# A change to a kernel

A Trainium2 kernel in Tile for eight cores. Each change is traced through the code before it is run; then its result is given, and at the end why.

## The inputs

From the reference program:

~~~python
kernel_name = 'mk_seq_preln_d1_jaxref_r4_6215c9'
~~~

The reference program's inputs, by name, type and shape, before any split over the cores:

~~~text
L0_attn_x: bfloat16 [8, 1024, 256]
L0_attn_in_proj_w: bfloat16 [1024, 256]
L0_attn_conv_w: bfloat16 [512, 512, 4]
L0_attn_conv_b: bfloat16 [512]
L0_attn_dt_w: bfloat16 [512, 512]
L0_attn_dt_b: bfloat16 [512]
L0_attn_A_log: bfloat16 [512, 16]
L0_attn_D: bfloat16 [512]
L0_attn_B_w: bfloat16 [16, 512]
L0_attn_C_w: bfloat16 [16, 512]
L0_attn_out_w: bfloat16 [256, 512]
L0_ffn_gate_w: bfloat16 [8, 256]
L0_ffn_w_gate: bfloat16 [8, 256, 352]
L0_ffn_w_up: bfloat16 [8, 256, 352]
L0_ffn_w_down: bfloat16 [8, 352, 256]
L0_ffn_sw_gate: bfloat16 [256, 352]
L0_ffn_sw_up: bfloat16 [256, 352]
L0_ffn_sw_down: bfloat16 [352, 256]
L0_ffn_shared_gate_w: bfloat16 [1, 256]
~~~

## The kernel

This version passes the check below.

~~~python
from contextlib import ExitStack, nullcontext
from concourse import mybir
from concourse.masks import make_identity
OP = mybir.AluOpType
ACT = mybir.ActivationFunctionType
BF = mybir.dt.bfloat16
F32 = mybir.dt.float32
C8 = ("core_a", "core_b", "hbm")
GROUPS = [list(range(8))]
T, DM, DI, NS = 1024, 256, 512, 16
SIZES = (384, 384, 256)
STARTS = (0, 384, 768)
NCH = len(SIZES)
LM = max(SIZES)
E, I = 8, 352
ITS = [(0, 128), (128, 128), (256, 96)]
EPS_A, EPS_B = 1.078125, 9.275972843170166e-07
EXPM5 = 0.006737946999085467
def input_shard_spec():
    return {"L0_attn_x": (C8, None, None)}
def kernel(tc, ins, outs):
    nc = tc.nc
    V, S, G, PE, SP = nc.vector, nc.scalar, nc.gpsimd, nc.tensor, nc.sync
    g = {k.split("_", 1)[1]: v for k, v in ins.items()}
    x_d = g["attn_x"]
    with ExitStack() as st:
        const = st.enter_context(tc.sbuf_pool(name="const", bufs=1))
        chk = st.enter_context(tc.sbuf_pool(name="chk", bufs=2))
        ring = st.enter_context(tc.sbuf_pool(name="ring", bufs=4))
        wk = st.enter_context(tc.sbuf_pool(name="wk", bufs=2))
        sm = st.enter_context(tc.sbuf_pool(name="sm", bufs=2))
        ident = const.tile([128, 128], BF, name="ident")
        make_identity(nc, ident[:])
        load_cm = tc.sbuf_pool(name="load", bufs=1)
        load = load_cm.__enter__()
        ps0_cm = tc.psum_pool(name="ps0", bufs=8)
        ps0 = ps0_cm.__enter__()
        def pst(shape, dt=F32):
            return ps0.tile(list(shape), dt, name="ps0_t", tag="ps0_t")
        cw = []
        for a in range(4):
            t = load.tile([128, DI * 4], BF, name=f"cw{a}")
            cw.append(t)
        xs = const.tile([128, 8, DM], BF, name="xs")
        def ld_cw(a):
            SP.dma_start(out=cw[a][:], in_=g["attn_conv_w"][a * 128:(a + 1) * 128, :, :].rearrange("o i k -> o (i k)"))
        ld_cw(0)
        SP.dma_start(out=xs[:], in_=x_d[0, :, :].rearrange("(a p) c -> p a c", p=128))
        for a in range(1, 4):
            ld_cw(a)
        ipx = load.tile([128, 4, DM], BF, name="ipx")
        SP.dma_start(out=ipx[:], in_=g["attn_in_proj_w"][0:DI, :].rearrange("(a p) c -> p a c", p=128))
        bcw = load.tile([32, DI], BF, name="bcw")
        SP.dma_start(out=bcw[0:16, :], in_=g["attn_B_w"][:, :])
        SP.dma_start(out=bcw[16:32, :], in_=g["attn_C_w"][:, :])
        dtw = load.tile([128, 4, DI], BF, name="dtw")
        SP.dma_start(out=dtw[:], in_=g["attn_dt_w"][:, :].rearrange("(a p) i -> p a i", p=128))
        alog = load.tile([128, 4, NS], BF, name="alog")
        S.dma_start(out=alog[:], in_=g["attn_A_log"][:, :].rearrange("(a p) n -> p a n", p=128))
        small = load.tile([128, 3, 4], BF, name="small")
        with nc.allow_non_contiguous_dma("per-channel vectors"):
            for k, nm in enumerate(("attn_conv_b", "attn_dt_b", "attn_D")):
                S.dma_start(out=small[:, k, :], in_=g[nm][:].rearrange("(a p) -> p a", p=128))
        ipz = load.tile([128, 4, DM], BF, name="ipz")
        SP.dma_start(out=ipz[:], in_=g["attn_in_proj_w"][DI:2 * DI, :].rearrange("(a p) c -> p a c", p=128))
        ow = load.tile([128, 2, DI], BF, name="ow")
        SP.dma_start(out=ow[:], in_=g["attn_out_w"][:, :].rearrange("(a p) i -> p a i", p=128))
        gw = load.tile([9, DM], BF, name="gw")
        SP.dma_start(out=gw[0:8, :], in_=g["ffn_gate_w"][:, :])
        SP.dma_start(out=gw[8:9, :], in_=g["ffn_shared_gate_w"][:, :])
        mhalf = const.tile([128, 8], F32, name="mhalf")
        V.memset(mhalf[:], -0.5)
        zer = const.tile([1, 512], BF, name="zer")
        V.memset(zer[:], 0.0)
        NBM = LM // 64
        duT = [const.tile([65, NBM, 4, 128], BF, name=f"duT{i}") for i in range(2)]
        Bd = [const.tile([65, NBM, NS, 64], BF, name=f"Bd{i}") for i in range(2)]
        eps = const.tile([1, 2, 512], BF, name="eps")
        V.memset(eps[:, 0, :], EPS_A)
        V.memset(eps[:, 1, :], EPS_B)
        for i in range(2):
            S.dma_start(out=duT[i][64:65, :, :, :].rearrange("p a b c -> p (a b c)").rearrange("p (x y) -> p x y", y=512),
                        in_=eps[:, 0, :].unsqueeze(1).to_broadcast([1, NBM, 512]))
            S.dma_start(out=Bd[i][64:65, :, :, :].rearrange("p a b c -> p (a b c)").rearrange("p (x y) -> p x y", y=512),
                        in_=eps[:, 1, :].unsqueeze(1).to_broadcast([1, 2 * NBM, 512]))
        xnT = const.tile([128, 2, 3 + T], BF, name="xnT")
        V.memset(xnT[:, :, 0:3], 0.0)
        hl = const.tile([128, 4, NS], BF, name="hl")
        zs = const.tile([128, 4, T], BF, name="zs")
        last_act = [None]
        def act(*args, **kw):
            with tc.issue_after(last_act[0]) if last_act[0] is not None else nullcontext():
                i = S.activation(*args, **kw)
            last_act[0] = i.ins if hasattr(i, "ins") else i
        def ln_stats(mv, src):
            stt = sm.tile([128, 6], F32, name="stt")
            V.bn_stats(stt[:], src)
            V.bn_aggr(mv, stt[:])
        def ln_rstd(mv, n):
            rs = sm.tile([128, n], F32, name="rs", padded_shape=[128, 4])
            ve = sm.tile([128, n], F32, name="ve", padded_shape=[128, 4])
            V.tensor_scalar(ve[:], mv[:, 0:n, 1], 1e-5, None, OP.add)
            G.tensor_tensor(rs[:], ve[:], mhalf[:, 0:n], OP.pow)
            return rs
        def ln1(lo, hi, pst):
            mv = sm.tile([128, 4, 2], F32, name="mv")
            for tt in range(lo, hi):
                ln_stats(mv[:, tt - lo, :], xs[:, tt, :])
            rs = ln_rstd(mv, hi - lo)
            for tt in range(lo, hi):
                xn = wk.tile([128, DM], BF, name="xn")
                V.tensor_scalar(xn[:], xs[:, tt, :], mv[:, tt - lo, 0:1], rs[:, tt - lo:tt - lo + 1], OP.subtract, OP.mult)
                pt = pst((128, 2, 128), BF)
                for cc_ in range(2):
                    PE.transpose(pt[:, cc_, :], xn[:, cc_ * 128:(cc_ + 1) * 128], ident[:])
                a = tt * 128 + 3
                S.copy(xnT[:, :, a:a + 128], pt[:])
        cwT = load.tile([128, 4, 4, DI], BF, name="cwT")
        wcv = const.tile([128, 8, DI], BF, name="wcv")
        ln1(0, 3, pst)
        for k in range(4):
            for ib in range(4):
                p0 = pst((128, DI), BF)
                for a in range(4):
                    PE.transpose(p0[:, a * 128:(a + 1) * 128],
                                 cw[a][:].rearrange("o (i k) -> o i k", k=4)[:, ib * 128:(ib + 1) * 128, k], ident[:])
                if (k * 4 + ib) % 2:
                    V.tensor_copy(cwT[:, k, ib, :], p0[:])
                else:
                    S.copy(cwT[:, k, ib, :], p0[:])
        for k in range(4):
            for c in range(2):
                p1 = pst((128, DI))
                for ib in range(4):
                    PE.matmul(p1[:], lhsT=ipx[:, ib, c * 128:(c + 1) * 128], rhs=cwT[:, k, ib, :], start=(ib == 0), stop=(ib == 3))
                if c:
                    V.tensor_copy(wcv[:, c * 4 + k, :], p1[:])
                else:
                    S.copy(wcv[:, c * 4 + k, :], p1[:])
        bcT = const.tile([128, 4, 32], BF, name="bcT")
        p5 = pst((128, 4, 32), BF)
        for ib in range(4):
            PE.transpose(p5[:, ib, :], bcw[:, ib * 128:(ib + 1) * 128], ident[0:32, 0:32])
        V.tensor_copy(bcT[:], p5[:])
        dtT = const.tile([128, 4, DI], BF, name="dtT")
        for ib in range(4):
            p2 = pst((128, DI), BF)
            for a in range(4):
                PE.transpose(p2[:, a * 128:(a + 1) * 128], dtw[:, a, ib * 128:(ib + 1) * 128], ident[:])
            V.tensor_copy(dtT[:, ib, :], p2[:])
        smf = const.tile([128, 3, 4], F32, name="smf")
        V.tensor_copy(smf[:], small[:])
        hdtb = const.tile([128, 4], F32, name="hdtb")
        V.tensor_scalar(hdtb[:], smf[:, 1, :], 0.5, None, OP.mult)
        An = const.tile([128, 4, NS], F32, name="An")
        act(An[:], alog[:], ACT.Exp)
        V.tensor_scalar(An[:], An[:], -1.0, None, OP.mult)
        dD = const.tile([128, 4, 128], BF, name="dD")
        for a in range(4):
            V.tensor_scalar(dD[:, a, :], ident[:], smf[:, 2, a:a + 1], None, OP.mult)
        zT = const.tile([128, 2, DI], BF, name="zT")
        owT = const.tile([128, 4, DM], BF, name="owT")
        gT = const.tile([128, 2, 9], BF, name="gT")
        def late_consts():
            for c in range(2):
                p4 = ps((128, 4, 128), BF)
                for a in range(4):
                    PE.transpose(p4[:, a, :], ipz[:, a, c * 128:(c + 1) * 128], ident[:])
                S.copy(zT[:, c, :], p4[:].rearrange("p a b -> p (a b)"))
            for ib in range(4):
                p4 = ps((128, 2, 128), BF)
                for a in range(2):
                    PE.transpose(p4[:, a, :], ow[:, a, ib * 128:(ib + 1) * 128], ident[:])
                S.copy(owT[:, ib, :], p4[:].rearrange("p a b -> p (a b)"))
            p6 = ps((128, 2, 16), BF)
            for c in range(2):
                PE.transpose(p6[:, c, 0:9], gw[:, c * 128:(c + 1) * 128], ident[0:9, 0:9])
            S.copy(gT[:], p6[:, :, 0:9])
        ps0_cm.__exit__(None, None, None)
        psw = st.enter_context(tc.psum_pool(name="psw", bufs=3, reuse_waits="tile"))
        psb = st.enter_context(tc.psum_pool(name="psb", bufs=2, reuse_waits="tile"))
        psy = st.enter_context(tc.psum_pool(name="psy", bufs=1, reuse_waits="tile"))
        pso = st.enter_context(tc.psum_pool(name="pso", bufs=1, reuse_waits="tile"))
        c_d = nc.dram_tensor("c_scr", [NCH, 16, LM], BF)
        w_d = nc.dram_tensor("w_scr", [NCH, 9, LM], BF)
        def ps(shape, dt=F32):
            return psw.tile(list(shape), dt, name="psw_t", tag="psw_t")
        chunks = [dict() for _ in range(NCH)]
        def phase_a(c):
            d = chunks[c]
            t0, L = STARTS[c], SIZES[c]
            NB = L // 64
            u = chk.tile([128, 4, L], BF, name="u", padded_shape=[128, 4, LM])
            for o in range(4):
                pu = ps((128, L))
                n = 0
                for k in range(4):
                    for cc_ in range(2):
                        PE.matmul(pu[:], lhsT=wcv[:, cc_ * 4 + k, o * 128:(o + 1) * 128], rhs=xnT[:, cc_, t0 + k:t0 + k + L],
                                  start=(n == 0), stop=(n == 7))
                        n += 1
                S.activation(u[:, o, :], pu[:], ACT.Identity, bias=smf[:, 0, o:o + 1])
                yield
            pb = ps((16, L))
            for k in range(4):
                PE.matmul(pb[:], lhsT=bcT[:, k, 16:32], rhs=u[:, k, :], start=(k == 0), stop=(k == 3))
            bcs = wk.tile([16, L], BF, name="bcs", padded_shape=[16, LM])
            S.copy(bcs[:], pb[:])
            SP.dma_start(out=c_d[c, :, 0:L], in_=bcs[:])
            Cb = []
            for q in range(4):
                b = chk.tile([128, 4, L], BF, name=f"cb{q}", padded_shape=[128, 4, LM])
                SP.dma_start(out=b[:], in_=c_d[c, q * 4:q * 4 + 4, 0:L].unsqueeze(0).to_broadcast([128, 4, L]))
                Cb.append(b)
            pbt = ps((64, NB, NS))
            for tb in range(NB):
                for k in range(4):
                    PE.matmul(pbt[:, tb, :], lhsT=u[:, k, tb * 64:(tb + 1) * 64], rhs=bcT[:, k, 0:16], start=(k == 0), stop=(k == 3))
            btk = wk.tile([64, NB, NS], BF, name="btk", padded_shape=[64, NBM, NS])
            V.tensor_copy(btk[:], pbt[:])
            bd = Bd[c % 2]
            yield
            dt = chk.tile([128, 4, L], F32, name="dt", padded_shape=[128, 4, LM])
            dT = duT[c % 2]
            yg = chk.tile([128, 4, L], BF, name="yg", bufs=1, padded_shape=[128, 4, LM])
            d.update(u=u, Cb=Cb, dt=dt, bd=bd, dT=dT, yg=yg)
            def mk_bd(q, eng):
                eng.tensor_tensor(bd[0:64, 0:NB, q * 4:q * 4 + 4, :],
                                  btk[:, :, q * 4:q * 4 + 4].unsqueeze(3).to_broadcast([64, NB, 4, 64]),
                                  ident[0:64, 0:64].unsqueeze(1).unsqueeze(1).to_broadcast([64, NB, 4, 64]), OP.mult)
            for o in range(4):
                pd = ps((128, L))
                for k in range(4):
                    PE.matmul(pd[:], lhsT=dtT[:, k, o * 128:(o + 1) * 128], rhs=u[:, k, :], start=(k == 0), stop=(k == 3))
                th = wk.tile([128, L], F32, name="th", padded_shape=[128, LM])
                S.activation(th[:], pd[:], ACT.Tanh, bias=hdtb[:, o:o + 1], scale=0.5)
                V.tensor_scalar(th[:], th[:], 0.5, 0.5, OP.mult, OP.add)
                V.tensor_scalar(dt[:, o, :], th[:], 1e-4, 1.0, OP.max, OP.min)
                du = wk.tile([128, L], BF, name="du", padded_shape=[128, LM])
                V.tensor_tensor(du[:], dt[:, o, :], u[:, o, :], OP.mult)
                pd = ps((64, NB, 128), BF)
                for tb in range(NB):
                    PE.transpose(pd[:, tb, :], du[:, tb * 64:(tb + 1) * 64], ident[:])
                S.copy(dT[0:64, 0:NB, o, :], pd[:])
                mk_bd(o, V if c == 0 and o < 2 else G)
                yield
        def zgate(lo, hi):
            for o in range(4):
                pz = ps((128, hi - lo))
                for cc_ in range(2):
                    PE.matmul(pz[:], lhsT=zT[:, cc_, o * 128:(o + 1) * 128], rhs=xnT[:, cc_, 3 + lo:3 + hi],
                              start=(cc_ == 0), stop=(cc_ == 1))
                act(zs[:, o, lo:hi], pz[:], ACT.Silu)
        a_t, py_t = {}, {}
        def exps(k):
            c, m = divmod(k, 8)
            if c >= NCH:
                return
            o, q = divmod(m, 2)
            L = SIZES[c]
            a = ring.tile([128, 8, L], BF, name="a", bufs=3, padded_shape=[128, 8, LM])
            for j in range(8):
                act(a[:, j, :], chunks[c]["dt"][:, o, :], ACT.Exp, scale=An[:, o, q * 8 + j:q * 8 + j + 1])
            V.tensor_scalar(a[:], a[:], EXPM5, None, OP.max)
            a_t[k] = a
        def scan_group(c, o, q):
            d = chunks[c]
            L = SIZES[c]
            NB = L // 64
            if q == 0:
                py_t[0] = psy.tile([128, L], F32, name="py", padded_shape=[128, 512])
                PE.matmul(py_t[0][:], lhsT=dD[:, o, :], rhs=d["u"][:, o, :], start=True, stop=False)
            py = py_t[0]
            h = ring.tile([128, 4, L], BF, name="h", bufs=4, padded_shape=[128, 4, LM])
            a = a_t[c * 8 + o * 2 + q // 2]
            for j in range(4):
                n = q * 4 + j
                pb = psb.tile([128, L], F32, name="pb", padded_shape=[128, 512])
                for tb in range(NB):
                    PE.matmul(pb[:, tb * 64:(tb + 1) * 64], lhsT=d["dT"][:, tb, o, :], rhs=d["bd"][:, tb, n, :],
                              start=True, stop=True)
                V.tensor_tensor_scan(h[:, j, :], a[:, n % 8, :], pb[:],
                                     0.0 if c == 0 else hl[:, o, n:n + 1], op0=OP.mult, op1=OP.add)
            if c < NCH - 1:
                V.tensor_copy(hl[:, o, q * 4:q * 4 + 4], h[:, :, L - 1])
            G.tensor_tensor(h[:], h[:], d["Cb"][q][:], OP.mult)
            for j in range(4):
                PE.matmul(py[:], lhsT=ident[:], rhs=h[:, j, :], start=False, stop=(q == 3 and j == 3))
            if q == 3:
                V.tensor_tensor(d["yg"][:, o, :], py[:], zs[:, o, STARTS[c]:STARTS[c] + L], OP.mult)
        def scan(c, extra, nx):
            done = 0
            for k in range(16):
                if k % 2 == 0:
                    exps(c * 8 + k // 2 + 2)
                scan_group(c, k // 4, k % 4)
                want = (k + 1) * nx // 16 if c else (k + 1) * nx // 11
                while done < want:
                    next(extra, None)
                    done += 1
            for _ in extra:
                pass
        def moe(c):
            d = chunks[c]
            L = SIZES[c]
            TT, T0 = L // 128, STARTS[c] // 128
            last = c == NCH - 1
            x1 = bc.tile([128, TT, DM], F32, name="x1", padded_shape=[128, LM // 128, DM])
            x2T = bc.tile([128, 2, L], BF, name="x2T", padded_shape=[128, 2, LM])
            wT = bc.tile([9, L], BF, name="wT", padded_shape=[9, LM])
            mv = sm.tile([128, 4, 2], F32, name="mv")
            for tt in range(TT):
                po = ps((128, DM))
                for k in range(4):
                    PE.matmul(po[:], lhsT=d["yg"][:, k, tt * 128:(tt + 1) * 128], rhs=owT[:, k, :],
                              start=(k == 0), stop=(k == 3))
                V.tensor_tensor(x1[:, tt, :], po[:], xs[:, T0 + tt, :], OP.add)
                ln_stats(mv[:, tt, :], x1[:, tt, :])
                yield
            rs = ln_rstd(mv, TT)
            for tt in range(TT):
                x2 = wk.tile([128, DM], BF, name="x2")
                V.tensor_scalar(x2[:], x1[:, tt, :], mv[:, tt, 0:1], rs[:, tt:tt + 1], OP.subtract, OP.mult)
                pt = ps((128, 2, 128), BF)
                for cc_ in range(2):
                    PE.transpose(pt[:, cc_, :], x2[:, cc_ * 128:(cc_ + 1) * 128], ident[:])
                S.copy(x2T[:, :, tt * 128:(tt + 1) * 128], pt[:])
                yield
            pl = ps((128, TT, 9))
            for tt in range(TT):
                for cc_ in range(2):
                    PE.matmul(pl[:, tt, :], lhsT=x2T[:, cc_, tt * 128:(tt + 1) * 128], rhs=gT[:, cc_, :],
                              start=(cc_ == 0), stop=(cc_ == 1))
            lg = sm.tile([128, TT, 9], F32, name="lg", padded_shape=[128, 4, 9])
            V.tensor_copy(lg[:], pl[:])
            m8 = sm.tile([128, TT, 8], F32, name="m8", padded_shape=[128, 4, 8])
            for tt in range(TT):
                V.max(m8[:, tt, :], lg[:, tt, 0:8])
            lm = sm.tile([128, TT, 8], F32, name="lm", padded_shape=[128, 4, 8])
            V.tensor_tensor(lm[:], lg[:, :, 0:8], m8[:, :, 0:1].to_broadcast([128, TT, 8]), OP.subtract)
            act(lm[:], lm[:], ACT.Exp)
            we = sm.tile([128, TT, 8], F32, name="we", padded_shape=[128, 4, 8])
            V.tensor_tensor(we[:], lg[:, :, 0:8], m8[:, :, 1:2].to_broadcast([128, TT, 8]), OP.is_ge)
            V.tensor_tensor(we[:], we[:], lm[:], OP.mult)
            su = sm.tile([128, TT], F32, name="su", padded_shape=[128, 4])
            V.tensor_reduce(su[:], we[:], mybir.AxisListType.X, OP.add)
            V.reciprocal(su[:], su[:])
            w9 = sm.tile([128, TT, 9], BF, name="w9", padded_shape=[128, 4, 9])
            V.tensor_tensor(w9[:, :, 0:8], we[:], su[:].unsqueeze(2).to_broadcast([128, TT, 8]), OP.mult)
            sg = sm.tile([128, TT], F32, name="sg", padded_shape=[128, 4])
            S.activation(sg[:], lg[:, :, 8], ACT.Tanh, scale=0.5)
            V.tensor_scalar(w9[:, :, 8], sg[:], 0.5, 0.5, OP.mult, OP.add)
            pw = ps((9, TT, 128), BF)
            for tt in range(TT):
                PE.transpose(pw[:, tt, :], w9[:, tt, :], ident[:])
            S.copy(wT[:], pw[:].rearrange("p a b -> p (a b)"))
            SP.dma_start(out=w_d[c, :, 0:L], in_=wT[:])
            wb = bc.tile([128, 9, L], BF, name="wb", padded_shape=[128, 9, LM])
            SP.dma_start(out=wb[:], in_=w_d[c, :, 0:L].unsqueeze(0).to_broadcast([128, 9, L]))
            pos = pso.tile([128, 4, DM], F32, name="pos")
            for i in range((TT + 1) // 2):
                PE.matmul(pos[:, 2 * i:2 * i + 2, :], lhsT=zer[:, 0:128], rhs=zer[:].rearrange("p (a b) -> p a b", a=2),
                          start=True, stop=False, skip_group_check=True)
            yield
            for e0 in range(0, 9, 3):
                sl, wts = {}, {}
                for e in range(e0, e0 + 3):
                    wg = bc.tile([128, 2, I], BF, name="wg", bufs=3)
                    wu = bc.tile([128, 2, I], BF, name="wu", bufs=4)
                    wd = bc.tile([128, 3, DM], BF, name="wd", bufs=4)
                    sg_, su_, sd_ = ((g["ffn_w_gate"][e, :, :], g["ffn_w_up"][e, :, :], g["ffn_w_down"][e, :, :]) if e < 8 else
                                     (g["ffn_sw_gate"][:, :], g["ffn_sw_up"][:, :], g["ffn_sw_down"][:, :]))
                    SP.dma_start(out=wg[:], in_=sg_.rearrange("(c p) i -> p c i", p=128))
                    SP.dma_start(out=wu[:], in_=su_.rearrange("(c p) i -> p c i", p=128))
                    SP.dma_start(out=wd[:, 0:2, :], in_=sd_[0:256, :].rearrange("(k p) h -> p k h", p=128))
                    SP.dma_start(out=wd[0:96, 2, :], in_=sd_[256:352, :])
                    wts[e] = (wu, wd)
                    for it, (o, sz) in enumerate(ITS):
                        pg = ps((128, L))
                        for cc_ in range(2):
                            PE.matmul(pg[0:sz, :], lhsT=wg[:, cc_, o:o + sz], rhs=x2T[:, cc_, :], start=(cc_ == 0), stop=(cc_ == 1))
                        sl[e, it] = bc.tile([128, L], BF, name="sl", bufs=10, padded_shape=[128, LM])
                        act(sl[e, it][0:sz, :], pg[0:sz, :], ACT.Silu)
                yield
                for e in range(e0, e0 + 3):
                    wu, wd = wts[e]
                    xe = bc.tile([128, 2, L], BF, name="xe", bufs=2, padded_shape=[128, 2, LM])
                    V.tensor_tensor(xe[:], x2T[:], wb[:, e, :].unsqueeze(1).to_broadcast([128, 2, L]), OP.mult)
                    for it, (o, sz) in enumerate(ITS):
                        pu = ps((128, L))
                        for cc_ in range(2):
                            PE.matmul(pu[0:sz, :], lhsT=wu[:, cc_, o:o + sz], rhs=xe[:, cc_, :], start=(cc_ == 0), stop=(cc_ == 1))
                        av = bc.tile([128, L], BF, name="av", bufs=2, padded_shape=[128, LM])
                        V.tensor_tensor(av[0:sz, :], sl[e, it][0:sz, :], pu[0:sz, :], OP.mult)
                        for tt in range(TT):
                            PE.matmul(pos[:, tt, :], lhsT=av[0:sz, tt * 128:(tt + 1) * 128], rhs=wd[0:sz, it, :],
                                      start=False, stop=(e == 8 and it == 2), skip_group_check=True)
                        yield
            fin = bc.tile([128, TT, DM], BF, name="fin", padded_shape=[128, LM // 128, DM])
            d["fin"] = fin
            for tt in range(TT):
                V.tensor_tensor(fin[:, tt, :], pos[:, tt, :], x1[:, tt, :], OP.add)
        def send(c):
            TT = SIZES[c] // 128
            for i0 in range(0, TT, 2):
                ix = range(i0, min(TT, i0 + 2))
                got = [bc.tile([128, 8, DM], BF, name="got", bufs=2) for _ in ix]
                with tc.collective(replica_groups=GROUPS, shared_outs=[t_[:] for t_ in got], sems=len(got)) as cc:
                    ks = [cc.remote_dma_broadcast_einops(t_[:], chunks[c]["fin"][:, i, :], remote_sem=sem, repeat="R p f -> S p R f")
                          for t_, i, sem in zip(got, ix, cc.sems)]
                    for t_, k, sem in zip(got, ks, cc.sems):
                        cc.wait_inc(sem, k, acquire=[t_[:]])
                for t_, i in zip(got, ix):
                    t0 = STARTS[c] + i * 128
                    SP.dma_start(out=outs[0][:, t0:t0 + 128, :].rearrange("r p f -> p r f"), in_=t_[:])
        def seq(*gens):
            for x in gens:
                yield from x
        def zstep(lo, hi):
            zgate(lo, (lo + hi) // 2)
            zgate((lo + hi) // 2, hi)
            yield
        for _ in phase_a(0):
            pass
        exps(0)
        exps(1)
        late_consts()
        ln1(3, 6, ps)
        ln1(6, 8, ps)
        load_cm.__exit__(None, None, None)
        bc = st.enter_context(tc.sbuf_pool(name="bc", bufs=1, reuse_waits="tile"))
        zgate(0, SIZES[0])
        scan(0, seq(phase_a(1), zstep(384, 1024)), 11)
        scan(1, seq(phase_a(2), moe(0)), 47)
        send(0)
        scan(2, moe(1), 37)
        send(1)
        for _ in moe(2):
            pass
        send(2)
~~~

## The check

Each version is built for the chip and then run in the instruction-level simulator with its race detector on. The run must end, and the outputs must be finite and agree with the reference within bounds. A version can fail by a data race, a semaphore race, a deadlock, NaN or inf, wrong values, a read of memory that it has not written, or a refusal by the build. The simulator fills memory that was never written with NaN and refuses most reads of bytes that still belong to an earlier tile. Tile gives a tile its slot at its first write; tiles of one tag take their slots in the order in which the code first writes them, while other ready work may be reordered; a deadlock over slots is found when the kernel is built.

## Change 1, to the kernel above

~~~diff
--- before.py
+++ after.py
@@ -263,29 +263,39 @@
                 act(a[:, j, :], chunks[c]["dt"][:, o, :], ACT.Exp, scale=An[:, o, q * 8 + j:q * 8 + j + 1])
             V.tensor_scalar(a[:], a[:], EXPM5, None, OP.max)
             a_t[k] = a
+        def raw(i):
+            return i.ins if hasattr(i, "ins") else i
+        h_t, last_b = {}, [None]
         def scan_group(c, o, q):
             d = chunks[c]
             L = SIZES[c]
             NB = L // 64
-            if q == 0:
-                py_t[0] = psy.tile([128, L], F32, name="py", padded_shape=[128, 512])
-                PE.matmul(py_t[0][:], lhsT=dD[:, o, :], rhs=d["u"][:, o, :], start=True, stop=False)
-            py = py_t[0]
-            h = ring.tile([128, 4, L], BF, name="h", bufs=4, padded_shape=[128, 4, LM])
+            h = ring.tile([128, 4, L], BF, name="h", bufs=5, padded_shape=[128, 4, LM])
             a = a_t[c * 8 + o * 2 + q // 2]
             for j in range(4):
                 n = q * 4 + j
-                pb = psb.tile([128, L], F32, name="pb", padded_shape=[128, 512])
-                for tb in range(NB):
-                    PE.matmul(pb[:, tb * 64:(tb + 1) * 64], lhsT=d["dT"][:, tb, o, :], rhs=d["bd"][:, tb, n, :],
-                              start=True, stop=True)
+                with tc.high_priority(offset=400):
+                    pb = psb.tile([128, L], F32, name="pb", padded_shape=[128, 512])
+                    for tb in range(NB):
+                        last_b[0] = raw(PE.matmul(pb[:, tb * 64:(tb + 1) * 64], lhsT=d["dT"][:, tb, o, :], rhs=d["bd"][:, tb, n, :],
+                                                  start=True, stop=True))
                 V.tensor_tensor_scan(h[:, j, :], a[:, n % 8, :], pb[:],
                                      0.0 if c == 0 else hl[:, o, n:n + 1], op0=OP.mult, op1=OP.add)
             if c < NCH - 1:
                 V.tensor_copy(hl[:, o, q * 4:q * 4 + 4], h[:, :, L - 1])
             G.tensor_tensor(h[:], h[:], d["Cb"][q][:], OP.mult)
-            for j in range(4):
-                PE.matmul(py[:], lhsT=ident[:], rhs=h[:, j, :], start=False, stop=(q == 3 and j == 3))
+            h_t[c, o, q] = h
+        def y_group(c, o, q):
+            d = chunks[c]
+            L = SIZES[c]
+            h = h_t.pop((c, o, q))
+            with tc.issue_after(last_b[0]):
+                if q == 0:
+                    py_t[0] = psy.tile([128, L], F32, name="py", padded_shape=[128, 512])
+                    PE.matmul(py_t[0][:], lhsT=dD[:, o, :], rhs=d["u"][:, o, :], start=True, stop=False)
+                py = py_t[0]
+                for j in range(4):
+                    PE.matmul(py[:], lhsT=ident[:], rhs=h[:, j, :], start=False, stop=(q == 3 and j == 3))
             if q == 3:
                 V.tensor_tensor(d["yg"][:, o, :], py[:], zs[:, o, STARTS[c]:STARTS[c] + L], OP.mult)
         def scan(c, extra, nx):
@@ -294,6 +304,12 @@
                 if k % 2 == 0:
                     exps(c * 8 + k // 2 + 2)
                 scan_group(c, k // 4, k % 4)
+                g_ = c * 16 + k - 2
+                if g_ >= 0:
+                    y_group(g_ // 16, g_ % 16 // 4, g_ % 4)
+                if c == NCH - 1 and k == 15:
+                    y_group(c, 3, 2)
+                    y_group(c, 3, 3)
                 want = (k + 1) * nx // 16 if c else (k + 1) * nx // 11
                 while done < want:
                     next(extra, None)
~~~

### Trace

1. The diff, in order.
 - `raw`, `h_t` and `last_b` are Python bookkeeping.
 - `h` in `ring` goes from `bufs=4` to `bufs=5`.
 - The `dD` matmul that opens `py` leaves `scan_group`.
 - The `pb` matmuls go under `tc.high_priority(offset=400)`, and the last is kept in `last_b[0]`.
 - The identity matmuls into `py` move to `y_group`, behind `tc.issue_after(last_b[0])`; the `yg` write moves to `y_group` too, outside that block.
 - `scan` calls `y_group` for group `c * 16 + k - 2`, two groups late. Only the last chunk drains its two remaining groups.

2. Space for the fifth `h`. A slot is 4 x 384 x 2 = 3072 bytes per partition. Does it still fit? The kernel is densely packed, so the bytes are added.
 - `const`: ident 256, xs 4096, mhalf 32, zer 1024, duT 12288, Bd 24576, eps 2048, xnT 4108, hl 128, zs 8192, wcv 8192, bcT 256, dtT 4096, smf 48, hdtb 16, An 256, dD 1024, zT 2048, owT 2048, gT 36. Sum 74768.
 - `chk`: u 6144, four cb 24576, dt 12288, yg 3072. Sum 46080.
 - `ring`: a 3 x 6144 = 18432; h before 12288, after 15360.
 - `wk`, two buffers: (512 + 768 + 192 + 1536 + 768 + 512) x 2 = 8576.
 - `sm`, two buffers: (24 + 16 + 16 + 32 + 144 + 128 + 128 + 128 + 16 + 72 + 16) x 2 = 1440.

3. The last region is shared in time by `load` and `bc`.
 - `load`: cw 16384, ipx 2048, bcw 1024, dtw 4096, alog 128, small 24, ipz 2048, ow 2048, gw 512, cwT 16384. Sum 44696.
 - `bc`: x1 3072, x2T 1536, wT 768, wb 6912, wg 4224, wu 5632, wd 6144, sl 7680, xe 3072, av 1536, fin 1536, got 8192. Sum 50304, the larger one.
 - Before: 74768 + 46080 + 30720 + 8576 + 1440 + 50304 = 211888. After: 214960.
 - Rounding small tiles up to 32 bytes adds about 300 bytes to both.

4. The limit. The Trainium skill's SBUF page gives 224 KiB active per partition, about 208 KiB (212992 bytes) after the 16 KiB descriptor scratch. The old total lies about 800 bytes under that with rounding; the new one lies about 2 KiB over. `bc` is opened with all of the other SBUF pools except `load` still live, so nothing is freed for it. On this figure the `bc` pool cannot be placed. The one soft point is the word "about" in the limit.

5. Slots of `h`. Group g's slot is that of g-5, last read in `y_group(g-5)`, which is traced during group g-3. Its `issue_after` edge is to the last `pb` matmul of g-3. That matmul needs scans of g-3 only, which need the slot of g-8. The chain runs backwards only, so no cycle arises.

6. `psy` has one buffer. `py` of row o+1 opens in `y_group(c, o+1, 0)`, after the `yg` multiply of row o was traced. The accumulation flags keep their sequence: `dD` with `start=True`, then sixteen identity matmuls, the last with `stop`. `psw`, `psb` and `pos` keep separate tiles. Moving the opening matmul does not split a group.

7. Lifetime of `u`. Does `phase_a(2)` overwrite `u` of chunk 0 before a late read? `y_group(0,3,0)` reads it at c=0, k=14, and chunk 2's `u` is written from c=1, k=0. The late groups 14 and 15 have q of 2 and 3 and do not read `u`. Closed by `if q == 0:`.

8. `yg`, chunk 0 to `moe(0)`. At c=1, k=0 runs group 14, at k=1 group 15, which writes `yg` row 3 of chunk 0. Extra steps wanted at k=0..3 are 47//16 = 2, 5, 8, 11. `phase_a(2)` yields 4 + 1 + 4 = 9 times, so `moe(0)` begins on step 10, at k=3. All four rows are written by then. Chunk 1's `yg` is first written in group 19, at k=5; `moe(0)` has made its three `po` reads by step 12, at k=4. This boundary holds.

9. `yg`, chunk 1 to `moe(1)`. `scan(2, moe(1), 37)` has no `phase_a` in front. At c=2, k=0: `scan_group(2,0,0)`, then g_ = 30, so `y_group(1,3,2)`. Then want = 37 // 16 = 2, so two steps of `moe(1)` run. Their matmuls take `lhsT=d["yg"][:, k, tt * 128:(tt + 1) * 128]` for k in 0..3, row 3 included. Row 3 of chunk 1 is written only by `y_group(1,3,3)`, called at c=2, k=1. The reads for tt=0 and tt=1 come first in the code, so the dependency becomes write-after-read. The single `yg` slot holds chunk 0's bytes there. This is a read of another tile's data, certain on every schedule.

10. Engines and operands. The matmuls, the vector multiply and the Pool multiply keep their operands and memories; only their place changes. `last_b[0]` is set before the first `y_group`, since `scan_group` runs first. The final drain at c=2, k=15 covers groups 45 (in-loop), 46 and 47, so `moe(2)` reads complete rows.

11. Weighing. Two faults stand. The early read of `yg` row 3 in step 9 is certain once the kernel runs. The space overflow of step 4 is met earlier, while pools are placed, and misses by about 2 KiB against the stated 208 KiB. The forecast is a refusal by the build for lack of SBUF space; if the true limit is slightly larger, the read of a foreign tile follows.

Verdict before the run: the build refuses it (chance of passing: 3 in 100).

### Result

The version was refused by the build.

~~~text
ValueError: Not enough space for pool "bc" with 49.125 kb per partition, max_allocated=0 in MemoryType.SB. There was 46.75 kb per partition left
Pool allocated at kernel.py:488
~~~

## Trying a fix

Steps 2 to 4 found it: the fifth `h` slot adds 3072 bytes, so `bc` needs 49.125 kb where 46.75 kb is left, 2432 bytes short. Dead space elsewhere must supply that, keeping `bufs=5`. Step 9's early `yg` read needs mending too.

~~~diff
--- before.py
+++ after.py
@@ -76,5 +76,5 @@
         duT = [const.tile([65, NBM, 4, 128], BF, name=f"duT{i}") for i in range(2)]
         Bd = [const.tile([65, NBM, NS, 64], BF, name=f"Bd{i}") for i in range(2)]
-        eps = const.tile([1, 2, 512], BF, name="eps")
+        eps = load.tile([1, 2, 512], BF, name="eps")
         V.memset(eps[:, 0, :], EPS_A)
         V.memset(eps[:, 1, :], EPS_B)
@@ -109,5 +109,5 @@
             rs = ln_rstd(mv, hi - lo)
             for tt in range(lo, hi):
-                xn = wk.tile([128, DM], BF, name="xn")
+                xn = wk.tile([128, DM], BF, name="xn", tag="xn")
                 V.tensor_scalar(xn[:], xs[:, tt, :], mv[:, tt - lo, 0:1], rs[:, tt - lo:tt - lo + 1], OP.subtract, OP.mult)
                 pt = pst((128, 2, 128), BF)
@@ -312,4 +312,6 @@
                     y_group(c, 3, 3)
                 want = (k + 1) * nx // 16 if c else (k + 1) * nx // 11
+                if c == NCH - 1 and k == 0:
+                    want = 0
                 while done < want:
                     next(extra, None)
@@ -336,5 +338,5 @@
             rs = ln_rstd(mv, TT)
             for tt in range(TT):
-                x2 = wk.tile([128, DM], BF, name="x2")
+                x2 = wk.tile([128, DM], BF, name="x2", tag="xn")
                 V.tensor_scalar(x2[:], x1[:, tt, :], mv[:, tt, 0:1], rs[:, tt:tt + 1], OP.subtract, OP.mult)
                 pt = ps((128, 2, 128), BF)
~~~

Moving `eps` to `load` frees 2048 bytes of `const`; one tag for `xn` and `x2` frees 1024. That leaves 49.75 kb for `bc`, 640 bytes to spare, and `load` stays smaller than `bc`. With `want = 0` at k=0 of the last chunk, `moe(1)` starts after `y_group(1, 3, 3)`. The remaining risk is the scheduling of `issue_after` with `high_priority`, which no run has yet reached; the slot chains all run backwards. Chance of passing: 85 in 100.

The patched version passed the check.

The run confirms that the version fits and passes the check; the patched version was not run on a chip. The patch cures the shortage for the check and keeps the fifth `h` slot. It moves the two `moe(1)` steps of the last chunk's first group to its second group, where `want` is 4; the guard's need rests on the code, since no run tested it alone. `bufs=4` for `h` would also free enough space, at the price of the fifth slot.

## Why change 1 failed

All pools that are live when the last one opens must fit one partition's budget together; the refusal shows this, and the SBUF page of the Trainium skill gives that budget as about 208 KiB. Before the change, the four `h` slots left `bc` 640 bytes to spare.

A read traced before the write that should feed it is not ordered behind that write. Before the change, `scan_group` wrote all four rows of chunk 1's `yg` before `moe(1)` began.

On a chip. The build refuses this version, so no program exists and nothing reaches a chip.

The trace in hindsight. The forecast was right: steps 2 to 4 decided it. Step 4's "about 800 bytes under" is 640 by the message, so some 160 bytes either lie outside the listed tiles or are missing from the 208 KiB figure; the overrun, put at about 2 KiB, is 2432 bytes. The doubt over the word "about" in the limit is settled: the true budget does not admit the version.

Step 9's second fault never ran, since the build stopped first. Its order holds on the printed code: 37 // 16 = 2 steps of `moe(1)` run at k=0, before `y_group(1,3,3)` at k=1. The patched version sets `want = 0` there, so its pass does not test what the read would have done.

To carry over. When a change raises `bufs`, or adds or enlarges a tile, in a nearly full kernel, add every live pool in bytes at each point where a pool opens, and compare the added bytes with the least slack left while the grown pool is live. Here that point is the opening of `bc`.
